# A change to a kernel

A Trainium2 kernel in Tile for eight cores. Each change is traced through the code before it is run; then its result is given, and at the end why.

## The inputs

From the reference program:

~~~python
kernel_name = 'mk_hybrid_d1_jaxref_r8_8b538b'
~~~

The reference program's inputs, by name, type and shape, before any split over the cores:

~~~text
L0_attn_a_x: bfloat16 [2, 1024, 128]
L0_attn_a_Wq: bfloat16 [128, 128]
L0_attn_a_Wk: bfloat16 [128, 128]
L0_attn_a_Wv: bfloat16 [128, 128]
L0_attn_a_Wo: bfloat16 [128, 128]
L0_attn_a_bo: bfloat16 [128]
L0_attn_b_Wq: bfloat16 [128, 128]
L0_attn_b_bq: bfloat16 [128]
L0_attn_b_Wk: bfloat16 [128, 128]
L0_attn_b_bk: bfloat16 [128]
L0_attn_b_Wv: bfloat16 [128, 128]
L0_attn_b_bv: bfloat16 [128]
L0_attn_b_Wo: bfloat16 [128, 128]
L0_attn_b_bo: bfloat16 [128]
L0_attn_b_gamma: bfloat16 [128]
L0_attn_b_beta: bfloat16 [128]
L0_ffn_router_w: bfloat16 [128, 8]
L0_ffn_router_b: bfloat16 [8]
L0_ffn_w1: bfloat16 [8, 128, 1024]
L0_ffn_w2: bfloat16 [8, 512, 128]
~~~

## The kernel

This version passes the check below. Parts that the changes do not touch are left out, as marked.

~~~python
import numpy as np
import concourse.bass as bass
from concourse import mybir
BF = mybir.dt.bfloat16
F32 = mybir.dt.float32
ACT = mybir.ActivationFunctionType
ALU = mybir.AluOpType
AX = mybir.AxisListType
ENG = mybir.EngineType
GROUPS = [list(range(8))]
P = 128
LNEXP = "natural_log_exp_and_others"
ISQ = float(1.0 / np.sqrt(8.0))
SHIFT = 1.15
C_ID, C_CAUSAL, C_SUB, C_C8, C_C448, C_E64, C_THR, C_TH3, C_IND, C_SEL, C_PW, C_SLOT, C_N = 0, 128, 256, 260, 268, 276, 284, 308, 332, 348, 364, 367, 373
def input_shard_spec():
    return {"L0_attn_a_x": ("core_a", None, None)}
def _const_table():
    k = np.arange(P)
    t = np.zeros((P, C_N), np.float32)
    t[:, C_ID:C_ID + 128] = np.eye(P)
    t[:, C_CAUSAL:C_CAUSAL + 128] = k[:, None] <= k[None, :]
# ... lines 23 to 29 left out
    t[:, C_THR:C_THR + 24] = np.tile(64.0 * np.arange(1, 4), 8)
    t[:, C_TH3:C_TH3 + 24] = np.repeat(np.arange(3), 8)
    t[:, C_IND:C_IND + 16] = k[:, None] // 8 == np.arange(16)[None, :]
    t[:, C_SLOT:C_SLOT + 6] = k[:, None] + 128 * np.arange(6)
    t[:, C_PW:C_PW + 3] = 8.0 ** np.arange(3)
    for g in range(4):
# ... lines 36 to 38 left out
def _core_table():
    t = np.zeros((4, P, 3), np.float32)
    c = np.arange(P) // 32
    for j in range(4):
        t[j, :, 0] = c < j
        t[j, :, 1] = -(c >= j).astype(np.float32)
        t[j, :, 2] = -256.0 * (4 - j) + 1e-5
    return t.reshape(4 * P, 3)
def kernel(tc, ins, outs):
    with tc.manual_schedule(engines={ENG.PE, ENG.Activation, ENG.DVE, ENG.Pool, ENG.SP}):
        _kernel(tc, ins, outs)
def _kernel(tc, ins, outs):
# ... lines 51 to 53 left out
    V, S, T, G = nc.vector, nc.scalar, nc.tensor, nc.gpsimd
    D = nc.sync
    const_d = nc.inline_tensor(_const_table())
    core_d = nc.inline_tensor(_core_table())
    with tc.sbuf_pool(name="w", bufs=1) as w, tc.sbuf_pool(name="act", bufs=1) as a, tc.sbuf_pool(name="rot", bufs=5) as rot, tc.sbuf_pool(name="rotu", bufs=9) as rotu:
        warm = w.tile([P, 512], BF, name="warm")
        V.memset(warm[:], 0.0)
        x_sb = w.tile([P, 8, P], BF, name="x_sb")
# ... lines 62 to 64 left out
        xo_sb = w.tile([P, 2, P], BF, name="xo_sb")
        D.dma_start(out=xo_sb[:], in_=x[0, bass.ds(jj * 256, 256), :].rearrange("(b p) c -> p b c", p=P))
        wa = w.tile([P, 4, P], BF, name="wa")
        cst = w.tile([P, C_N], F32, name="cst")
        S.dma_start(out=cst[:], in_=const_d[:, :])
        for i, n in ((0, "Wq"), (1, "Wk"), (3, "Wo"), (2, "Wv")):
            S.dma_start(out=wa[:, i, :], in_=ins["L0_attn_a_" + n][:, :])
        S.preload_act_table_set(LNEXP)
        ct = w.tile([P, 3], F32, name="ct")
        D.dma_start(out=ct[:], in_=core_d[bass.ds(jj * 128, 128), :])
        xr_sb = w.tile([P, 2, P], BF, name="xr_sb")
        D.dma_start(out=xr_sb[:], in_=x[0, bass.ds(jj * 256, 256), :].rearrange("(p b) c -> p b c", b=2))
        def bcast_row(name, key, n):
            t = w.tile([P, n], BF, name=name)
            D.dma_start(out=t[:], in_=ins[key][:].rearrange("(o n) -> o n", o=1).broadcast_to([P, n]))
            return t
        bo_a = bcast_row("bo_a", "L0_attn_a_bo", P)
        rw = w.tile([P, 8], BF, name="rw")
        D.dma_start(out=rw[:], in_=ins["L0_ffn_router_w"][:, :])
        rb = bcast_row("rb", "L0_ffn_router_b", 8)
        w1 = w.tile([P, 8, 1024], BF, name="w1")
        w2 = w.tile([P, 8, 4, P], BF, name="w2")
        w1o = [w.tile([P, 1024], BF, name="w1o%d" % q) for q in range(3)]
        w2o = [w.tile([P, 4, P], BF, name="w2o%d" % q) for q in range(3)]
# ... lines 89 to 91 left out
        wb = w.tile([P, 4, P], BF, name="wb")
        for i, n in enumerate(("Wq", "Wk", "Wv", "Wo")):
            D.dma_start(out=wb[:, i, :], in_=ins["L0_attn_b_" + n][:, :])
        bqr = w.tile([1, 4, 3, 32], BF, name="bqr")
        one_b = w.tile([1, 256], BF, name="one_b")
        bqc = w.tile([P, 1], BF, name="bqc")
# ... lines 98 to 100 left out
        bv = w.tile([P, 1], BF, name="bv")
# ... lines 102 to 104 left out
        bet = bcast_row("bet", "L0_attn_b_beta", P)
        ident = cst[:, C_ID:C_ID + 128]
        causal = cst[:, C_CAUSAL:C_CAUSAL + 128]
        sub = cst[:, C_SUB:C_SUB + 4]
# ... lines 109 to 113 left out
        eps = w.tile([P, 1], F32, name="eps")
        V.memset(eps[:], 1e-5)
        ones32 = w.tile([P, P], F32, name="ones32")
        V.memset(ones32[:], 1.0)
        at = a.tile([P, 2, 256], F32, name="at")
        V.memset(at[:, 1, 0:128], 0.0)
        xm = a.tile([P, 8, 129], F32, name="xm")
        V.memset(xm[:, :, 128:129], 1.0)
        ones_b = w.tile([P, 256], BF, name="ones_b")
        G.memset(ones_b[:], 1.0)
        ones24 = w.tile([P, 24], F32, name="ones24")
        G.memset(ones24[:], 1.0)
        scan = [a.tile([P, 25], F32, name="scan%d" % i) for i in range(2)]
        for i in range(2):
            G.memset(scan[i][:, 0:1], 0.0)
        kst = w.tile([P, 4, 1024], BF, name="kst")
        vst = w.tile([P, 8, 16, 17], BF, name="vst")
        slot_id = w.tile([P, 704], mybir.dt.float16, name="slot_id")
        G.iota(slot_id[:], pattern=[[1, 704]], base=0, channel_multiplier=0, allow_small_or_imprecise_dtypes=True)
        ident_b = w.tile([P, P], BF, name="ident_b")
        G.tensor_copy(ident_b[:], ident)
        ident_h = w.tile([P, P], mybir.dt.float16, name="ident_h")
        oh_z = {t: a.tile([P, 3, 8], BF, name="oh_" + t) for t in "123"}
        for t in "123":
            G.memset(oh_z[t][:, 0, :], 0.0)
        def warm_pe(ps, n):
            for _ in range(n):
                T.matmul(ps, warm[:, 0:128], warm[:, 0:ps.shape[-1]], start=True, stop=True)
        def rstd(var, tag, nb, scale=1.0, a=a):
            lnv = a.tile([P, nb], F32, name="lnv_" + tag)
            r = a.tile([P, nb], F32, name="r_" + tag)
            S.activation(lnv[:], var, ACT.Ln, bias=eps[:], scale=scale)
            S.activation(r[:], lnv[:], ACT.Exp, scale=-0.5)
            return r
        def stats2(srcs, tag):
            st = a.tile([P, 2, 6], F32, name="st_" + tag)
            mv = a.tile([P, 2, 2], F32, name="mv_" + tag)
            for b in range(2):
                V.bn_stats(st[:, b, :], srcs[b])
            for b in range(2):
                V.bn_aggr(mv[:, b, :], st[:, b, :])
            return mv
        def ln_apply(dst, src, mv, r, b):
            V.tensor_scalar(dst, src, mv[:, b, 0:1], r[:, b:b + 1], ALU.subtract, ALU.mult)
        rw32 = w.tile([P, 8], F32, name="rw32")
        csum = w.tile([P, 8], F32, name="csum")
        with tc.psum_pool(name="psA", bufs=1) as pa:
            wps = pa.tile([P, 512], F32, name="wps")
            warm_pe(wps, 8)
            st8 = a.tile([P, 8, 6], F32, name="st8")
            mean = a.tile([P, 8], F32, name="mean8")
            dm = a.tile([P, 8], F32, name="dm8")
            var = a.tile([P, 8], F32, name="var8")
# ... lines 167 to 171 left out
            V.scalar_tensor_tensor(dm[:], dm[:], 32.0, dm[:], ALU.mult, ALU.mult)
            V.tensor_scalar(mean[:], mean[:], 0.5, None, ALU.mult)
            V.tensor_tensor(var[:], var[:], dm[:], ALU.add)
            r8 = rstd(var[:], "x", 8, 1.0 / 128)
            mvo = stats2([xo_sb[:, 0, :], xo_sb[:, 1, :]], "o")
            a_ps = pa.tile([P, P], F32, name="a_ps")
            b_ps = pa.tile([P, P], F32, name="b_ps")
            ab = w.tile([P, 2, P], F32, name="ab")
            T.matmul(a_ps[:], wa[:, 0, :], wa[:, 1, :], start=True, stop=True)
            S.activation(ab[:, 0, :], a_ps[:], ACT.Copy, scale=0.01)
            ro = rstd(mvo[:, :, 1], "o", 2)
            tp = pa.tile([P, P], BF, name="woT_ps", tag="s_ps")
            T.transpose(tp[:], wa[:, 3, :], ident_b[:])
            woT = w.tile([P, P], BF, name="woT")
            warm_pe(wps[:], 3)
            wr = a.tile([P, 8], F32, name="wr8")
            V.tensor_scalar(wr[:], r8[:], ct[:, 0:1], None, ALU.mult)
            wn = a.tile([P, 8], F32, name="wn8")
            V.scalar_tensor_tensor(wn[:], mean[:], -1.0, wr[:], ALU.mult, ALU.mult)
            xon = a.tile([P, 2, P], F32, name="xon")
            def xon_part(q):
                V.tensor_scalar(xon[:, q, :], xo_sb[:, q, :], mvo[:, q, 0:1], ro[:, q:q + 1], ALU.subtract, ALU.mult)
            def xm_part(b):
                if b == 7:
                    G.tensor_scalar(xm[:, b, 0:128], x_sb[:, b, :], wr[:, b:b + 1], wn[:, b:b + 1], ALU.mult, ALU.add)
                elif b in (2, 5):
                    S.activation(xm[:, b, 0:128], x_sb[:, b, :], ACT.Identity, scale=wr[:, b:b + 1], bias=wn[:, b:b + 1])
                else:
                    V.tensor_scalar(xm[:, b, 0:128], x_sb[:, b, :], wr[:, b:b + 1], wn[:, b:b + 1], ALU.mult, ALU.add)
            m_ps = pa.tile([P, 129], F32, name="m_ps")
            def m_mm(b):
                T.matmul(m_ps[:], xm[:, b, 0:128], xm[:, b, :], start=(b == 0), stop=(b == 5))
            ur = a.tile([P, 8], F32, name="ur8")
            un = a.tile([P, 8], F32, name="un8")
            uh = a.tile([P, 2, 8], BF, name="uh8")
            uns = a.tile([P, 1], F32, name="uns")
            def s_mm(k):
                for b in range(8):
                    T.matmul(s_ps[:], x_sb[:, b, :], uh[:, k, b:b + 1], start=(k == 0 and b == 0), stop=False)
            s_ps = pa.tile([P, 1], F32, name="s_ps", tag="wps")
            G.tensor_scalar(ur[:], r8[:], ct[:, 1:2], None, ALU.mult)
            G.tensor_copy(uh[:, 0, :], ur[:])
            G.tensor_tensor(un[:], mean[:], ur[:], ALU.mult)
# ... lines 215 to 229 left out
            xoT_ps = pa.tile([P, 256], F32, name="xoT_ps")
            for b in range(2):
                T.transpose(xoT_ps[:, b * P:(b + 1) * P], xon[:, b, :], ident)
            T.matmul(b_ps[:], wa[:, 2, :], woT[:], start=True, stop=True)
            xoT = a.tile([P, 256], F32, name="xoT")
# ... lines 235 to 239 left out
            g_ps = pa.tile([P, 256], F32, name="g_ps")
            T.matmul(g_ps[:], ab[:, 0, :], xoT[:], start=True, stop=True)
            gT = a.tile([P, 256], F32, name="gT")
            S.copy(gT[:], g_ps[:])
            xv_ps = pa.tile([P, 2, P], F32, name="xv_ps")
# ... lines 245 to 248 left out
            xv = a.tile([P, 2, 129], F32, name="xv")
            G.memset(xv[:, :, 128:129], 1.0)
            S.copy(xv[:, :, 0:128], xv_ps[:])
            m_sb = a.tile([P, 129], F32, name="m_sb")
            S.copy(m_sb[:], m_ps[:])
            at_ps = [pa.tile([P, 256], F32, name="at_ps%d" % k, tag=("xoT_ps", "g_ps")[k]) for k in range(2)]
# ... lines 255 to 257 left out
            mb = a.tile([P, 129], F32, name="mb")
# ... lines 259 to 262 left out
            s_mm(1)
            T.matmul(s_ps[:], ones32[:], uns[:], start=False, stop=True)
            s_sb = a.tile([P, 1], F32, name="s_sb")
            V.tensor_copy(s_sb[:], s_ps[:])
            mb_ps = pa.tile([P, P], F32, name="mb_ps", tag="a_ps")
            T.matmul(mb_ps[:], m_sb[:, 0:128], ab[:, 1, :], start=True, stop=True)
            S.copy(mb[:, 0:128], mb_ps[:])
            y_ps = [pa.tile([P, 129], F32, name="y_ps%d" % b, tag=("b_ps", "xv_ps")[b]) for b in range(2)]
            for b in range(2):
                for k in range(2):
                    T.matmul(y_ps[b][:], at[:, k, b::2], xv[:, k, :], start=(k == 0), stop=False)
                T.matmul(y_ps[b][:, 0:128], s_sb[:].broadcast_to([P, P]), ab[:, 1, :], start=False, stop=False)
                T.matmul(y_ps[b][:], gT[:, b::2], mb[:], start=False, stop=True)
            cs_ps = pa.tile([P, 8], F32, name="cs_ps", tag="s_ps")
            T.matmul(cs_ps[:], ones32[:], rw32[:], start=True, stop=True)
            S.copy(csum[:], cs_ps[:])
            xob = a.tile([P, 2, P], F32, name="xob")
            for b in range(2):
                G.tensor_tensor(xob[:, b, :], xr_sb[:, b, :], bo_a[:], ALU.add)
            den = a.tile([P, 2], F32, name="den")
            x1 = a.tile([P, 2, P], F32, name="x1")
            st_x1 = a.tile([P, 2, 6], F32, name="st_x1")
            for b in range(2):
                V.tensor_scalar(den[:, b:b + 1], y_ps[b][:, 128:129], ct[:, 2:3], None, ALU.add)
                V.reciprocal(den[:, b:b + 1], den[:, b:b + 1])
                if b == 1:
                    V.bn_stats(st_x1[:, 0, :], x1[:, 0, :])
                V.scalar_tensor_tensor(x1[:, b, :], y_ps[b][:, 0:128], den[:, b:b + 1], xob[:, b, :], ALU.mult, ALU.add)
        ind_b = w.tile([P, 16], BF, name="ind_b")
        wqk = w.tile([P, 2, 4, 3, 32], BF, name="wqk")
        upper_b = w.tile([P, P], BF, name="upper_b")
        e64_b = w.tile([P, 4, 8], BF, name="e64_b")
        wo32 = w.tile([P, P], F32, name="wo32")
        sel_b = w.tile([16, 16], BF, name="sel_b")
        sub_b = w.tile([P, 4], BF, name="sub_b")
        wk2 = w.tile([P, P], F32, name="wk2")
        wkh = w.tile([P, 16], F32, name="wkh")
        fb = {}
        def early_consts():
            G.tensor_tensor(upper_b[:], causal, ident, ALU.subtract)
            G.tensor_copy(ident_h[:], ident)
            G.memset(e64_b[:, 0:2, :], 0.0)
            for k in range(2):
                G.tensor_scalar(e64_b[:, 2 + k, :], cst[:, C_E64:C_E64 + 8], 1.0 / 128, None, ALU.mult)
        def late_consts():
            for k in range(3):
                G.tensor_copy(wqk[:, 0, :, k, :], wb[:, 0, :].rearrange("p (g i) -> p g i", g=4))
                G.tensor_copy(wqk[:, 1, :, k, :], wb[:, 1, :].rearrange("p (g i) -> p g i", g=4))
            G.tensor_copy(bqs[:], bqc[:])
            G.tensor_copy(wo32[:], wb[:, 3, :])
            G.tensor_copy(sel_b[:], cst[0:16, C_SEL:C_SEL + 16])
        bob = a.tile([P, P], F32, name="bob")
        bqs = w.tile([P, 1], F32, name="bqs")
        G.memset(one_b[:], 1.0)
        def weight_consts(pf):
            ps = pf.tile([P, 149], F32, name="wc_ps", tag="b4")
            T.matmul(ps[:, 5:21], ones32[:], wkh[:], start=True, stop=True)
            T.matmul(ps[:, 21:149], bv[:].broadcast_to([P, P]), wb[:, 3, :], start=True, stop=True)
            return ps
        def weight_consts_evac(ps):
            V.scalar_tensor_tensor(ind_b[:], ps[:, 5:21], SHIFT * SHIFT, cst[:, C_IND:C_IND + 16], ALU.mult, ALU.mult)
            V.tensor_tensor(bob[:], ps[:, 21:149], bo_b[:], ALU.add)
        def ffn(xin, tag, hl, res, a=a, last=None, st=None):
            nk = 2 if hl else 1
            sc = scan[0 if hl else 1]
            with tc.psum_pool(name="psF" + tag, bufs=1, reuse_waits="tile") as pf, tc.psum_pool(name="psG" + tag, bufs=3, reuse_waits="tile") as pg:
                wps = pf.tile([P, 512], F32, name="wps", tag="b2")
                t_ps = [pf.tile([P, P], F32, name="t_ps%d" % b, tag=("b0", "b4")[b]) for b in range(2)]
                lg_ps = pf.tile([P, 2, 8], F32, name="lg_ps", tag="b1")
                rt_ps = pf.tile([P, 5, 8], F32, name="rt_ps", tag="b3")
                tT = a.tile([P, 2, P], F32, name="tT_" + tag)
                mv = a.tile([P, 2, 2], F32, name="mv_" + tag)
                for b in range(2):
                    T.transpose(t_ps[b][:], xin[b], ident)
                    S.copy(tT[:, b, :], t_ps[b][:])
                for b in range(2):
                    T.matmul(lg_ps[:, b, :], tT[:, b, :], rw32[:], start=True, stop=True)
                warm_pe(wps[:], 8)
                for b in range(2):
                    if b == 0 and st is not None:
                        continue
                    if st is None:
                        st = a.tile([P, 2, 6], F32, name="st_" + tag)
                    V.bn_stats(st[:, b, :], xin[b])
                for b in range(2):
                    V.bn_aggr(mv[:, b, :], st[:, b, :])
                r = rstd(mv[:, :, 1], tag, 2, a=a)
                lt = a.tile([P, 2, 8], F32, name="lt_" + tag)
                ng = a.tile([P, 2, 8], F32, name="ng_" + tag)
                mn = a.tile([P, 2], F32, name="mn_" + tag)
                key = a.tile([P, 2, 8], F32, name="key_" + tag)
                km = a.tile([P, 2], F32, name="km_" + tag)
                ohp = oh_z[tag]
                oh = ohp[:, 1:3, :]
                nmr = a.tile([P, 2], F32, name="nmr_" + tag)
                for b in range(2):
                    V.scalar_tensor_tensor(lt[:, b, :], csum[:], mv[:, b, 0:1], lg_ps[:, b, :], ALU.mult, ALU.subtract)
                for b in range(2):
                    V.scalar_tensor_tensor(ng[:, b, :], lt[:, b, :], r[:, b:b + 1], rb[:], ALU.mult, ALU.subtract)
                V.scalar_tensor_tensor(nmr[:], mv[:, :, 0], -1.0, r[:], ALU.mult, ALU.mult)
                xnf = a.tile([P, 2, P], F32, name="xnf_" + tag)
                xh = a.tile([P, nk, 2, P], BF, name="xh_" + tag)
                for b in range(2):
                    if hl:
                        S.activation(xnf[:, b, :], xin[b], ACT.Identity, scale=r[:, b:b + 1], bias=nmr[:, b:b + 1])
                        G.tensor_copy(xh[:, 0, b, :], xnf[:, b, :])
                        G.tensor_tensor(xh[:, 1, b, :], xnf[:, b, :], xh[:, 0, b, :], ALU.subtract)
                    else:
                        S.activation(xh[:, 0, b, :], xin[b], ACT.Identity, scale=r[:, b:b + 1], bias=nmr[:, b:b + 1])
                V.tensor_reduce(mn[:], ng[:], AX.X, ALU.min)
                for b in range(2):
                    V.scalar_tensor_tensor(key[:, b, :], ng[:, b, :], mn[:, b:b + 1], c8, ALU.is_equal, ALU.mult)
                V.tensor_reduce(km[:], key[:], AX.X, ALU.max)
                V.tensor_tensor(oh, key[:], km[:].unsqueeze(2).broadcast_to([P, 2, 8]), ALU.is_equal)
                ex = a.tile([P, 2, 8], F32, name="ex_" + tag)
                prob = a.tile([P, 2], F32, name="prob_" + tag)
                for b in range(2):
                    S.activation(ex[:, b, :], ng[:, b, :], ACT.Exp, scale=-1.0, bias=mn[:, b:b + 1], accum_out=prob[:, b:b + 1])
                S.preload_act_table(ACT.Silu)
                one = ones_b[:, 0:128]
                for b in range(2):
                    T.matmul(rt_ps[:, 0, :], one, oh[:, b, :], start=(b == 0), stop=(b == 1))
                twice = lambda t: t.unsqueeze(1).broadcast_to([P, 2, 2, 8])
                T.matmul(rt_ps[:, 1:5, :], one, e64_b[:], start=True, stop=False)
                T.matmul(rt_ps[:, 1:5, :], one, twice(ohp[:, 0:2, :]), start=False, stop=False)
                T.matmul(rt_ps[:, 1:5, :], upper_b[:], twice(oh), start=False, stop=True)
                warm_pe(wps[:], 5)
                ov = a.tile([P, 8, 3], F32, name="ov_" + tag)
                dd = a.tile([P, 8], F32, name="dd_" + tag)
                ohg = a.tile([P, 2, 8], F32, name="ohg_" + tag)
                pa_ = a.tile([P, 2, 8], F32, name="pa_" + tag)
                pb_ = a.tile([P, 2, 8], F32, name="pb_" + tag)
                sa = a.tile([P, 2], F32, name="sa_" + tag)
                sb = a.tile([P, 2], F32, name="sb_" + tag)
                disp = a.tile([P, 2, 704], BF, name="disp_" + tag)
                oc = a.tile([1, 3, 8], F32, name="oc_" + tag)
                oe = a.tile([1, 3], F32, name="oe_" + tag)
                op = a.tile([1, 3], F32, name="op_" + tag)
                oi = a.tile([1, 1], mybir.dt.int32, name="oi_" + tag)
                slot = a.tile([P, 2], mybir.dt.float16, name="slot_" + tag)
                def disp_part(b, lo, hi):
                    V.tensor_scalar(disp[:, b, lo:hi], slot_id[:, lo:hi], sb[:, b:b + 1], sa[:, b:b + 1], ALU.subtract, ALU.is_equal)
                V.tensor_tensor(ov[:], rt_ps[:, 0, :].unsqueeze(2).broadcast_to([P, 8, 3]), thr.rearrange("p (a b) -> p a b", a=8), ALU.is_gt)
                V.scalar_tensor_tensor(ohg[:], rt_ps[:, 1:3, :], 64.0, oh, ALU.is_ge, ALU.mult)
                V.tensor_tensor_scan(sc[:, 1:25], ones24[:], ov[:].rearrange("p a b -> p (a b)"), 0.0, ALU.mult, ALU.add)
                V.tensor_tensor(pa_[:], oh, rt_ps[:, 3:5, :], ALU.mult)
                V.scalar_tensor_tensor(dd[:], sc[:, 0:22:3], 64.0, c448, ALU.mult, ALU.add)
                V.tensor_tensor(oc[:], sc[0:1, 3:25:3].unsqueeze(1).broadcast_to([1, 3, 8]), th3[0:1].rearrange("p (a b) -> p a b", a=3), ALU.is_le)
                V.tensor_reduce(sa[:], pa_[:], AX.X, ALU.add)
                for b in range(2):
                    V.scalar_tensor_tensor(pb_[:, b, :], ohg[:, b, :], 1.0, dd[:], ALU.mult, ALU.mult, accum_out=sb[:, b:b + 1])
                V.tensor_reduce(oe[:], oc[:], AX.X, ALU.add)
                disp_part(0, 0, 256)
                V.scalar_tensor_tensor(op[:], oe[:], 7.0, cst[0:1, C_PW:C_PW + 3], ALU.min, ALU.mult)
                disp_part(1, 0, 256)
                with nc.allow_low_precision(reason="small integers"):
                    V.tensor_reduce(oi[:], op[:], AX.X, ALU.add)
# ... lines 420 to 424 left out
                for q, reg in enumerate(regs):
                    D.dma_start(out=w1o[q][:], in_=ins["L0_ffn_w1"][bass.ds(reg, 1)].rearrange("a c f -> c (a f)"))
                for q, reg in enumerate(regs if hl else regs[:1]):
                    D.dma_start(out=w2o[q][:], in_=ins["L0_ffn_w2"][bass.ds(reg, 1)].rearrange("a (k p) d -> p (a k) d", p=P))
                xs = a.tile([P, nk, 704], BF, name="xs_" + tag)
                xa_ps = [[(pg if k else pf).tile([P, 256], F32, name="xa_ps%d%d" % (k, q), tag="h_ps" if k else ("b4", "b2")[q]) for q in range(2)] for k in range(nk)]
                xb_ps = pf.tile([P, nk, 192], F32, name="xb_ps", tag="b3")
                for q in range(2):
                    for k in range(nk):
                        for b in range(2):
                            T.matmul(xa_ps[k][q][:], xh[:, k, b, :], disp[:, b, q * 256:(q + 1) * 256], start=(b == 0), stop=(b == 1))
                for q in range(2):
                    if hl:
                        S.copy(xs[:, 0, q * 256:(q + 1) * 256], xa_ps[0][q][:])
                        V.tensor_copy(xs[:, 1, q * 256:(q + 1) * 256], xa_ps[1][q][:])
                    elif q == 0:
                        S.copy(xs[:, 0, 0:256], xa_ps[0][0][:])
                    else:
                        V.tensor_copy(xs[:, 0, 256:512], xa_ps[0][1][:])
                def dispatch_overflow():
                    for k in range(nk):
                        for b in range(2):
                            T.matmul(xb_ps[:, k, :], xh[:, k, b, :], disp[:, b, 512:704], start=(b == 0), stop=(b == 1))
                    V.tensor_copy(xs[:, :, 512:704], xb_ps[:])
                dT = a.tile([P, 6, 2, P], BF, name="dT_" + tag)
                slots = a.tile([P, 2, P], mybir.dt.float16, name="slots_" + tag)
                sl_ps = pf.tile([P, 2, P], F32, name="sl_ps", tag="b0")
                def make_dT():
                    for b in range(2):
                        T.matmul(sl_ps[:, b, :], slot[:, b:b + 1].broadcast_to([P, P]), ident_h[:], start=True, stop=True)
                    S.copy(slots[:], sl_ps[:])
                    for c in range(6 if hl else 4):
                        G.tensor_scalar(dT[:, c, :, :], slots[:], cst[:, C_SLOT + c:C_SLOT + c + 1], None, ALU.is_equal)
                ovr = []
                if not hl:
                    pk_ = V.value_load(oi[0:1, 0:1], min_val=0, max_val=511)
                    ovr.extend(V.snap((pk_ >> (3 * i)) & 7) for i in range(3))
                def copy_w2(q):
                    V.tensor_copy(w2o[q][:], w2[:, bass.ds(ovr[q], 1), :, :].rearrange("p a b c -> p (a b) c"))
                yA_ps = {}
                u_of = {}
                def up_mm(j):
                    h_ps = pg.tile([P, 8, 64], F32, name="h_ps", tag="h_ps")
                    xsl = xs[:, :, j * 64:(j + 1) * 64]
                    for ch in range(8):
                        wt = w1[:, j, ch * P:(ch + 1) * P] if j < 8 else w1o[j - 8][:, ch * P:(ch + 1) * P]
                        for k in range(nk):
                            T.matmul(h_ps[:, ch, :], wt, xsl[:, k, :], start=(k == 0), stop=(k == nk - 1))
                    return h_ps
                u32_of = {}
                def up_act(j, h_ps):
                    si = rot.tile([P, 256], F32, name="si")
                    S.activation(si[:], h_ps[:, 0:4, :].rearrange("p a b -> p (a b)"), ACT.Silu)
                    u_of[j] = rotu.tile([P, nk, 256], BF, name="u%d" % nk)
                    gg = h_ps[:, 4:8, :].rearrange("p a b -> p (a b)")
                    if hl:
                        u32_of[j] = rot.tile([P, 256], F32, name="u32")
                        V.tensor_tensor(u32_of[j][:], si[:], gg, ALU.mult)
                    else:
                        V.tensor_tensor(u_of[j][:, 0, :], si[:], gg, ALU.mult)
                def split(j):
                    if hl:
                        S.copy(u_of[j][:, 0, :], u32_of[j][:])
                        V.tensor_tensor(u_of[j][:, 1, :], u32_of[j][:], u_of[j][:, 0, :], ALU.subtract)
                def down(c):
                    js = (2 * c, 2 * c + 1) if c < 5 else (10,)
                    yA_ps[c] = pf.tile([P, P], F32, name="yA_ps%d" % c, tag=("b2", "b0", "b1", "b3", "b2", "b0")[c])
                    for ch in range(4):
                        for k in range(nk):
                            for j in js:
                                wt = w2[:, j, ch, :] if j < 8 else w2o[j - 8][:, ch, :]
                                T.matmul(yA_ps[c][64 * (j % 2):64 * (j % 2) + 64, :], u_of[j][:, k, ch * 64:(ch + 1) * 64], wt,
                                         start=(ch == 0 and k == 0), stop=(ch == 3 and k == nk - 1))
                ys = a.tile([P, nk, 6, P], BF, name="ys_" + tag)
                def evac(c):
                    n = P if c < 5 else 64
                    S.copy(ys[0:n, 0, c, :], yA_ps[c][0:n, :])
                    if hl:
                        V.tensor_tensor(ys[0:n, 1, c, :], yA_ps[c][0:n, :], ys[0:n, 0, c, :], ALU.subtract)
                o_ps = []
                def combine(cs, first, last):
                    if first:
                        o_ps.extend((pg.tile([P, P], F32, name="o_ps0", tag="h_ps"), pf.tile([P, P], F32, name="o_ps1", tag="b4")) if not hl
                                    else (pg.tile([P, P], F32, name="o_ps0", tag="h_ps"), pf.tile([P, P], F32, name="o_ps1", tag="b1")))
                    for b in range(2):
                        n = 0
                        for c in cs:
                            rows = P if c < 5 else 64
                            for k in range(nk):
                                T.matmul(o_ps[b][:], dT[0:rows, c, b, :], ys[0:rows, k, c, :], start=(first and n == 0), stop=(last and n == nk * len(cs) - 1))
                                n += 1
                prev = None
                for j in range(11):
                    if j == 8 and not hl:
                        down(2)
                    h = up_mm(j)
                    up_act(j, h)
                    if prev is not None:
                        split(prev)
                    prev = j
                    if not hl and j in (6, 7):
                        copy_w2(j - 5)
                    if not hl and j in (3, 4):
                        V.tensor_scalar(dT[:, j + 1, :, :], slots[:], cst[:, C_SLOT + j + 1:C_SLOT + j + 2], None, ALU.is_equal)
                    if j == 1:
                        make_dT()
                        dispatch_overflow()
                        if hl:
                            late_consts()
                            G.memset(vst[:, :, :, 16:17], 1.0)
                    elif j == 4:
                        V.reciprocal(prob[:], prob[:])
                        if hl:
                            V.tensor_tensor(wk2[:], wb[:, 1, :], wb[:, 1, :], ALU.mult)
                    elif j == 5:
                        if hl:
                            V.tensor_reduce(wkh[:], wk2[:].rearrange("p (h d) -> p h d", h=16), AX.X, ALU.add)
                    elif j == 9 and hl:
                        wc = weight_consts(pf)
                    lag = 6 if hl else 4
                    if j >= lag and j % 2 == 0 and (hl or j < 8):
                        down((j - lag) // 2)
                    if not hl and j == 10:
                        down(3)
                    if j >= lag + 2 and j % 2 == 0:
                        evac((j - lag - 2) // 2)
                    if not hl and j == 10:
                        combine((0, 1), True, False)
                        evac(3)
                split(prev)
                if hl:
                    down(3)
                    evac(2)
                down(4)
                if hl:
                    evac(3)
                    combine((0, 1, 2), True, False)
                evac(4)
                down(5)
                if not hl:
                    combine((2,), False, False)
                combine((3,), False, False)
                evac(5)
                if hl:
                    weight_consts_evac(wc)
                S.preload_act_table_set(LNEXP)
                combine((4,), False, False)
                combine((5,), False, True)
                if hl:
                    warm_pe(pf.tile([P, 512], F32, name="wps2", tag="b2")[:], 6)
                if last is not None:
                    last()
                for b in range(2):
                    V.scalar_tensor_tensor(res[b], o_ps[b][:], prob[:, b:b + 1], xin[b], ALU.mult, ALU.add)
        early_consts()
        def tail(a, ctxn, cT_ps, o_ps, x3, wps, check=None):
            cT = a.tile([P, 2, P], F32, name="cT")
            st = a.tile([P, 2, 6], F32, name="st_Y")
            mv = a.tile([P, 2, 2], F32, name="mv_Y")
            lnv = a.tile([P, 2], F32, name="lnv_Y")
            r = a.tile([P, 2], F32, name="r_Y")
            x3g = a.tile([P, 2, P], F32, name="x3g")
            for b in range(2):
                T.matmul(o_ps[b], ident, xnb[:, b, :], start=True, stop=False)
            for b in range(2):
                T.transpose(cT_ps[b], ctxn[:, b, :], ident)
                S.copy(cT[:, b, :], cT_ps[b])
            for b in range(2):
                T.matmul(o_ps[b], cT[:, b, :], wo32[:], start=False, stop=True)
            for b in range(2):
                V.bn_stats(st[:, b, :], o_ps[b])
            for b in range(2):
                V.bn_aggr(mv[:, b, :], st[:, b, :])
            if check is not None:
                check()
            warm_pe(wps[:].rearrange("p a b -> p (a b)"), 6)
            S.activation(lnv[:], mv[:, :, 1], ACT.Ln, bias=eps[:])
            S.activation(r[:], lnv[:], ACT.Exp, scale=-0.5)
            for b in range(2):
                V.scalar_tensor_tensor(x3g[:, b, :], o_ps[b], mv[:, b, 0:1], gam[:], ALU.subtract, ALU.mult)
            for b in range(2):
                V.scalar_tensor_tensor(x3[:, b, :], x3g[:, b, :], r[:, b:b + 1], x2b[:, b, :], ALU.mult, ALU.add)
        x2 = a.tile([P, 2, P], F32, name="x2")
        ffn([x1[:, b, :] for b in range(2)], "1", True, [x2[:, b, :] for b in range(2)], st=st_x1)
        G.memset(kst[96:100, :, :], 1.0)
        ag = [a.tile([P, 8, 256], BF, name="ag%d" % k) for k in range(2)]
        qst = w.tile([P, 4, 4, 256], BF, name="qst")
        xn3 = a.tile([P, 2, P], F32, name="xn3")
        xT3 = [a.tile([P, 256], BF, name="xT3_%d" % k) for k in range(2)]
        x3 = a.tile([P, 2, P], F32, name="x3")
        okz = a.tile([P, 2, 16], F32, name="okz")
        okm = a.tile([P, 1], F32, name="okm")
        oki = a.tile([1, 1], mybir.dt.int32, name="oki")
        ctxn = a.tile([P, 2, P], F32, name="ctxn")
        xnb = a.tile([P, 2, P], F32, name="xnb")
        x2b = a.tile([P, 2, P], F32, name="x2b")
        rz = a.tile([P, 2, 16], F32, name="rz")
        with tc.psum_pool(name="psC", bufs=1, reuse_waits="tile") as psc, tc.sbuf_pool(name="pt", bufs=12) as ppt:
            def q_mask(g, s, eng):
                eng.tensor_scalar(qst[0:100, g, s, :], qrep[0:100, g, :], sub[0:100, s:s + 1], None, ALU.mult)
            def bank(name, tag, shape):
                return psc.tile(shape, F32, name=name, tag=tag)
            kps = []
            def k0_mm(i, ks=(0, 1)):
                for k in ks:
                    T.matmul(kps[i][0:96, :], wqk[:, 1, 0, :, :].rearrange("p a b -> p (a b)"),
                             ag[k][:, bass.ds(avT + i, 1), :].rearrange("p a b -> p (a b)"), start=(k == 0), stop=(k == 1))
            def k0_hi(i, copy):
                copy(kst[0:96, 0, i * 256:(i + 1) * 256], kps[i][0:96, :])
            def k0_lo(i, c0=0, c1=256):
                kk = kst[64:96, 0, i * 256 + c0:i * 256 + c1]
                V.tensor_tensor(kk, kps[i][64:96, c0:c1], kk, ALU.subtract)
# ... lines 637 to 639 left out
            def score(n, pool, tag):
                u0 = sum(sizes[:n])
                m = sizes[n]
                s_ps = pool.tile([P, m if n < 2 else 3, 512], F32, name="s_ps", tag=tag)
                pt = ppt.tile([P, 3, 512], BF, name="pt")
                for i in range(m):
                    u = units[u0 + i]
                    g, pr, kb = u // 16, u // 8 % 2, u % 8
                    T.matmul(s_ps[:, i, :], kst[0:100, g, kb * P:(kb + 1) * P],
                             qst[0:100, g, 2 * pr:2 * pr + 2, :].rearrange("p a b -> p (a b)"), start=True, stop=True)
                    where[u] = pt[:, i, :]
                return lambda: S.activation(pt[:, 0:m, :], s_ps[:, 0:m, :], ACT.Exp, scale=ISQ)
            with tc.psum_pool(name="psQ", bufs=1) as pq:
                mv = stats2([x2[:, 0, :], x2[:, 1, :]], "B")
                r = rstd(mv[:, :, 1], "B", 2)
                q_of = [pq.tile([P, 256], F32, name="q%d_ps" % g)[:] for g in range(3)]
                wps = pq.tile([P, 1, 512], F32, name="nq_ps", tag="s0")[:, 0, :]
                n_ps = wps[:, 0:256]
                kB = bank("k0_ps2", "B", [P, 2, 256])
                tq = pq.tile([P, 2, 512], F32, name="tq_ps", tag="s1")
                t_ps = tq[:, 0, 0:256]
                q_of.append(kB[:, 1, :])
                qf_ps = bank("qf_ps", "A", [P, 256])[:]
                warm_pe(wps, 2)
                for b in range(2):
                    ln_apply(xn3[:, b, :], x2[:, b, :], mv, r, b)
                    T.transpose(t_ps[:, b * P:(b + 1) * P], xn3[:, b, :], ident)
                for g in range(4):
                    T.matmul(q_of[g][0:96], bqr[0:1, g, :, :].rearrange("p a b -> p (a b)"), one_b[:], start=True, stop=False)
                with tc.collective(replica_groups=GROUPS, shared_outs=[ag[0][:], ag[1][:]], sems=2) as cc:
                    S.copy(xT3[0][:], t_ps)
# ... lines 671 to 676 left out
                qsq = a.tile([P, 256], BF, name="qsq")
                S.activation(qsq[:], qf_ps, ACT.Square, bias=bqs[:])
                def q_mm(g):
                    for k in range(2):
                        T.matmul(q_of[g][0:96], wqk[:, 0, g, :, :].rearrange("p a b -> p (a b)"), xT3[k][:], start=False, stop=(k == 1))
                q_mm(0)
                T.matmul(n_ps[0:16, :], ind_b[:], qsq[:], start=True, stop=True)
                for g in range(1, 4):
                    q_mm(g)
                lnc = a.tile([16, 256], F32, name="lnc")
                cc_b = a.tile([16, 256], BF, name="cc_b")
                S.activation(lnc[:], n_ps[0:16, :], ACT.Ln, bias=eps[0:16, :])
                S.activation(cc_b[:], lnc[:], ACT.Exp, scale=0.5)
                qrep = a.tile([P, 4, 256], BF, name="qrep")
                kA = bank("k0_ps0", "A", [P, 256])
# ... lines 692 to 694 left out
                def q_hi(g):
                    S.copy(qrep[0:100, g, :], q_of[g][0:100])
                def q_lo(g):
                    V.tensor_tensor(qrep[32:64, g, :], q_of[g][32:64], qrep[32:64, g, :], ALU.subtract)
# ... lines 699 to 706 left out
                k0_mm(0, (0,))
                warm_pe(wps, 2)
                k0_mm(0, (1,))
                k0_mm(1)
                k0_mm(2)
                warm_pe(wps, 1)
                k0_hi(0, S.copy)
                k0_hi(1, S.copy)
# ... lines 715 to 725 left out
                for g in range(4):
                    for s in range(4):
                        if g or s > 1:
                            q_mask(g, s, G)
                for b in range(2):
                    G.tensor_tensor(xnb[:, b, :], xn3[:, b, :], bob[:], ALU.add)
                    G.tensor_tensor(x2b[:, b, :], x2[:, b, :], bet[:], ALU.add)
            with tc.psum_pool(name="psS", bufs=2, reuse_waits="tile") as pss:
                k_cur = [None]
                def k_mm(g, i, ks=(0, 1)):
                    if ks[0] == 0:
                        k_cur[0] = bank("kg_ps", "B", [P, 512])
                    k_ps = k_cur[0]
                    for k in ks:
                        T.matmul(k_ps[0:96, :], wqk[:, 1, g, :, :].rearrange("p a b -> p (a b)"), ag[k][:, bass.ds(avT + 2 * i, 2), :],
                                 start=(k == 0), stop=(k == 1))
                    if ks[-1] == 0:
                        return
                    kk = kst[:, g, i * 512:(i + 1) * 512]
                    V.tensor_copy(kk[0:96], k_ps[0:96, :])
                    V.tensor_tensor(kk[64:96], k_ps[64:96, :], kk[64:96], ALU.subtract)
                def v_mm(half):
                    v_ps = bank("v_ps", "A", [P, 4, P])
                    for q in range(4):
                        kb = half * 4 + q
                        o = (kb % 2) * P
                        for k in range(2):
                            T.matmul(v_ps[:, q, :], ag[k][:, bass.ds(avT + kb // 2, 1), o:o + P].rearrange("p a b -> p (a b)"), wb[:, 2, :],
                                     start=(k == 0), stop=(k == 1))
                    ks = slice(half * 4, half * 4 + 4)
                    vp = v_ps[:].rearrange("p q (h d) -> p q h d", h=16)
                    V.tensor_copy(vst[:, ks, :, 0:8], vp)
                    V.tensor_tensor(vst[:, ks, :, 8:16], vp, vst[:, ks, :, 0:8], ALU.subtract)
                c_of = {}
                def pv(pair, s, qb, k0=0, k1=8, opened=False):
                    h = 2 * pair + s
                    for kb in range(k0, k1):
                        T.matmul(c_of[h, qb], where[8 * pair + kb][:, s * 256 + qb * P:s * 256 + (qb + 1) * P],
                                 vst[:, kb, h, :], start=(kb == 0 and not opened), stop=(kb == 7 and (not opened or s + qb == 2)))
                def ctx_part(cs, h0):
                    n = cs[0].shape[1]
                    hs = slice(h0, h0 + n)
                    cx = [rot.tile([P, 8, 8], F32, name="cx") for qb in range(2)]
                    for qb in range(2):
                        V.tensor_scalar(rz[:, qb, hs], cs[qb][:, :, 16], 1e-30, None, ALU.max)
                        V.tensor_reduce(cx[qb][:, 0:n, :], cs[qb][:, :, 0:16].rearrange("p h (t d) -> p h d t", t=2), AX.X, ALU.add)
                    V.reciprocal(rz[:, :, hs], rz[:, :, hs])
                    for qb in range(2):
                        V.tensor_tensor(ctxn[:, qb, :].rearrange("p (h d) -> p h d", h=16)[:, hs, :], cx[qb][:, 0:n, :],
                                        rz[:, qb, hs].unsqueeze(2).broadcast_to([P, n, 8]), ALU.mult)
                def c_bank(name, tag, qbs, h0, n):
                    t = bank(name, tag, [P, len(qbs), n, 17])
                    for i, qb in enumerate(qbs):
                        for h in range(n):
                            c_of[h0 + h, qb] = t[:, i, h, :]
                    return t
# ... lines 782 to 814 left out
                cl3 = clb[:, 0:68].rearrange("p (h d) -> p h d", h=4)
                warm_pe(clb[:], 2)
                T.matmul(clb[:, 0:68], warm[:, 0:P], warm[:, 0:68], start=True, stop=False)
                for s in range(2):
                    for qb in range(2):
# ... lines 820 to 824 left out
                rl = a.tile([P, 2, 2], F32, name="rl")
                cxl = a.tile([P, 4, 8], F32, name="cxl")
                V.tensor_scalar(rl[:].rearrange("p h q -> p (h q)"), cl3[:, :, 16], 1e-30, None, ALU.max)
                V.tensor_reduce(cxl[:], cl3[:, :, 0:16].rearrange("p h (t d) -> p h d t", t=2), AX.X, ALU.add)
                V.reciprocal(rl[:], rl[:])
# ... lines 830 to 832 left out
            with tc.psum_pool(name="psT", bufs=1, reuse_waits="tile") as pst:
                wps = pst.tile([P, 1, 512], F32, name="wpst")
                cT_ps = [pst.tile([P, 512], F32, name="cT_ps%d" % b)[:, 0:P] for b in range(2)]
                o_ps = [pst.tile([P, 512], F32, name="o_ps%d" % b)[:, 0:P] for b in range(2)]
                ok_ps = pst.tile([P, 512], F32, name="ok_ps")
                warm_pe(wps[:, 0, :], 1)
                V.tensor_scalar(okz[:], rz[:], 1e-30, None, ALU.is_ge)
                V.scalar_tensor_tensor(okz[:], rz[:], 9e29, okz[:], ALU.is_le, ALU.mult)
                V.tensor_reduce(okm[:], okz[:].rearrange("p a b -> p (a b)"), AX.X, ALU.min)
                def check():
                    okp = ok_ps[0:1, 0:1]
                    T.matmul(okp, okm[:], ones32[:, 0:1], start=True, stop=True)
                    V.tensor_copy(oki[:], okp)
                tail(a, ctxn, cT_ps, o_ps, x3, wps, check)
        xf = a.tile([P, 2, P], BF, name="xf")
        flag = []
        def load_ok():
            flag.append(nc.values_load(oki[0:1, 0:1], min_val=0, max_val=P))
        def attention_safe():
            with tc.sbuf_pool(name="safe", bufs=1) as a2, tc.sbuf_pool(name="safer", bufs=2) as r2:
                ctx2 = a2.tile([P, 2, P], F32, name="ctx2")
                x32 = a2.tile([P, 2, P], F32, name="x32")
                with tc.psum_pool(name="psX", bufs=2) as px:
                    for g in range(4):
                        for s in range(4):
                            for qb in range(2):
                                h = 4 * g + s
                                sx_ps = px.tile([P, 1024], F32, name="sx_ps")
# ... lines 861 to 863 left out
                                mxr = r2.tile([P, 1], F32, name="mxr")
                                V.tensor_reduce(mxr[:], sx_ps[:], AX.X, ALU.max)
                                V.tensor_scalar(mxr[:], mxr[:], -ISQ, None, ALU.mult)
                                pr_ = r2.tile([P, 1024], BF, name="pr")
                                S.activation(pr_[:], sx_ps[:], ACT.Exp, scale=ISQ, bias=mxr[:])
                                pt_ps = px.tile([P, 8, P], BF, name="ptx_ps")
                                for kb in range(8):
                                    T.transpose(pt_ps[:, kb, :], pr_[:, kb * P:(kb + 1) * P], ident_b[:])
                                ptr = r2.tile([P, 8, P], BF, name="ptr")
                                V.tensor_copy(ptr[:], pt_ps[:])
                                cx_ps = px.tile([P, 17], F32, name="cx_ps")
                                for kb in range(8):
                                    T.matmul(cx_ps[:], ptr[:, kb, :], vst[:, kb, h, :], start=(kb == 0), stop=(kb == 7))
                                rzr = r2.tile([P, 1], F32, name="rzr")
                                cxr = r2.tile([P, 8], F32, name="cxr")
                                V.reciprocal(rzr[:], cx_ps[:, 16:17])
                                V.tensor_reduce(cxr[:], cx_ps[:, 0:16].rearrange("p (t d) -> p d t", t=2), AX.X, ALU.add)
                                V.tensor_scalar(ctx2[:, qb, h * 8:h * 8 + 8], cxr[:], rzr[:], None, ALU.mult)
                with tc.psum_pool(name="psY", bufs=1) as py:
                    tail(a2, ctx2, [py.tile([P, P], F32, name="cX_ps%d" % b)[:] for b in range(2)], [py.tile([P, P], F32, name="oX_ps%d" % b)[:] for b in range(2)],
                         x32, py.tile([P, 1, 512], F32, name="wX_ps"))
                ffn([x32[:, b, :] for b in range(2)], "3", False, [xf[:, b, :] for b in range(2)], a=a2)
        ffn([x3[:, b, :] for b in range(2)], "2", False, [xf[:, b, :] for b in range(2)], last=load_ok)
        with tc.If(flag[0] < P):
            attention_safe()
        fin = a.tile([P, 8, 256], BF, name="fin")
# ... lines 890 to 898 left out
~~~

## The check

Each version is built for the chip and then run in the instruction-level simulator with its race detector on. The run must end, and the outputs must be finite and agree with the reference within bounds. A version can fail by a data race, a semaphore race, a deadlock, NaN or inf, wrong values, a read of memory that it has not written, or a refusal by the build. The simulator fills memory that was never written with NaN and refuses most reads of bytes that still belong to an earlier tile. Tile gives a tile its slot at its first write; tiles of one tag take their slots in the order in which the code first writes them, while other ready work may be reordered; a deadlock over slots is found when the kernel is built.

## Change 1, to the kernel above

~~~diff
--- before.py
+++ after.py
@@ -379,6 +379,9 @@
                 for b in range(2):
                     S.activation(ex[:, b, :], ng[:, b, :], ACT.Exp, scale=-1.0, bias=mn[:, b:b + 1], accum_out=prob[:, b:b + 1])
                 S.preload_act_table(ACT.Silu)
+                if not hl:
+                    xp = a.tile([P, P], F32, name="xp_" + tag)
+                    G.tensor_scalar(xp[:], xin[1], prob[:, 1:2], None, ALU.mult)
                 one = ones_b[:, 0:128]
                 for b in range(2):
                     T.matmul(rt_ps[:, 0, :], one, oh[:, b, :], start=(b == 0), stop=(b == 1))
@@ -504,14 +507,14 @@
                 o_ps = []
                 def combine(cs, first, last):
                     if first:
-                        o_ps.extend((pg.tile([P, P], F32, name="o_ps0", tag="h_ps"), pf.tile([P, P], F32, name="o_ps1", tag="b4")) if not hl
+                        o_ps.extend((pg.tile([P, P], F32, name="o_ps0", tag="h_ps"), o1_ps) if not hl
                                     else (pg.tile([P, P], F32, name="o_ps0", tag="h_ps"), pf.tile([P, P], F32, name="o_ps1", tag="b1")))
                     for b in range(2):
                         n = 0
                         for c in cs:
                             rows = P if c < 5 else 64
                             for k in range(nk):
-                                T.matmul(o_ps[b][:], dT[0:rows, c, b, :], ys[0:rows, k, c, :], start=(first and n == 0), stop=(last and n == nk * len(cs) - 1))
+                                T.matmul(o_ps[b][:], dT[0:rows, c, b, :], ys[0:rows, k, c, :], start=(first and n == 0 and (hl or b == 0)), stop=(last and n == nk * len(cs) - 1))
                                 n += 1
                 prev = None
                 for j in range(11):
@@ -522,6 +525,9 @@
                     if prev is not None:
                         split(prev)
                     prev = j
+                    if not hl and j == 2:
+                        o1_ps = pf.tile([P, P], F32, name="o_ps1", tag="b4")
+                        T.matmul(o1_ps[:], ident, xp[:], start=True, stop=False)
                     if not hl and j in (6, 7):
                         copy_w2(j - 5)
                     if not hl and j in (3, 4):
@@ -567,15 +573,18 @@
                 evac(5)
                 if hl:
                     weight_consts_evac(wc)
-                S.preload_act_table_set(LNEXP)
+                if hl:
+                    S.preload_act_table_set(LNEXP)
                 combine((4,), False, False)
                 combine((5,), False, True)
                 if hl:
                     warm_pe(pf.tile([P, 512], F32, name="wps2", tag="b2")[:], 6)
                 if last is not None:
                     last()
-                for b in range(2):
+                for b in range(2 if hl else 1):
                     V.scalar_tensor_tensor(res[b], o_ps[b][:], prob[:, b:b + 1], xin[b], ALU.mult, ALU.add)
+                if not hl:
+                    S.activation(res[1], o_ps[1][:], ACT.Copy, scale=prob[:, 1:2])
         early_consts()
         def tail(a, ctxn, cT_ps, o_ps, x3, wps, check=None):
             cT = a.tile([P, 2, P], F32, name="cT")
~~~

### Trace

1. The hunks, in order.
   - Hunk 1 (`if not hl:` after the Silu preload) adds `xp`, an SBUF F32 `[128,128]` tile, 512 bytes per partition, in pool `a` (`a2` for tag "3"). Pool engine writes it from `xin[1]` and `prob[:, 1:2]`.
   - Hunk 2a: `combine` takes `o1_ps` instead of allocating `o_ps1` in tag "b4" when `hl` is false.
   - Hunk 2b: `start` becomes false for b = 1 in the non-`hl` case.
   - Hunk 3: at j == 2, non-`hl`, `o_ps1` (pool `pf`, tag "b4") is allocated and seeded with `ident` times `xp`, `start=True, stop=False`.
   - Hunk 4a: the LNEXP preload at the end of `ffn` is kept only for `hl`.
   - Hunk 4b: the last vector op runs only for b = 0 when not `hl`; `res[1]` comes from a ScalarE Copy with scale `prob[:, 1:2]`.

2. Arithmetic. `prob` after the two Exp instructions is the sum of exp(mn − ng), call it Z, since `accum_out=prob[:, b:b + 1]`. At j == 4, `V.reciprocal(prob[:], prob[:])` turns it to 1/Z in place. Old: res = o/Z + x. New for b = 1: (x·Z + o)/Z. These agree if `xp` uses Z and the final Copy uses 1/Z. The rounding is that of fp32, and Z is at least 1 because the largest term is exp(0), and at most 8. Each branch is the same value within fp32 rounding, and the output of tags "2" and "3" is `xf` in BF.

3. Does `xp` read Z, or could it read 1/Z? The read `G.tensor_scalar(xp[:], xin[1], prob[:, 1:2], ...)` stands in the code after the Exp that writes `prob[:, 1:2]` and before the reciprocal at j == 4. Tile tracks read-after-write and write-after-read through tile access history, so Pool waits for ScalarE's Exp, and the reciprocal waits for Pool. The final Copy follows the reciprocal in the code and takes a wait on VectorE. Column 0 of `prob` is used only by the remaining vector op, also after the reciprocal. Right values on both sides.

4. Operand rules for `xp`. `xin[1]` is `x3[:, 1, :]` or `x32[:, 1, :]`, both SBUF; `prob` is SBUF; `xp` is SBUF. The Trainium skill's PSUM page forbids GpSimd any PSUM operand, and none is here. Shapes are `[128,128]`, `[128,1]`, `[128,128]`, all F32. `x3` is fully written by the last loop of `tail`, b = 0 and 1, so no unwritten byte is read. Space growth is 512 bytes in each pool; no total can be formed.

5. Slot of tag "b4" in the non-`hl` call. The uses in order are: `t_ps[1]` ("b0","b4"), read by `S.copy(tT[:, 1, :], ...)`; `xa_ps[0][0]` from ("b4","b2")[q], read by `S.copy(xs[:, 0, 0:256], xa_ps[0][0][:])`; then `o_ps1`. `wc_ps` also bears "b4", but only under `elif j == 9 and hl`. At j == 2 the dispatch copies are already in the code, ahead of the loop, so `xa_ps[0][0]` is released by an earlier ScalarE copy. From j = 2 to the end, is "b4" wanted by another tile? `sl_ps` is "b0", `xb_ps` is "b3", and `yA_ps` runs b2, b0, b1, b3, b2, b0. None is "b4". Holding the bank longer therefore blocks nobody. Pool `pf` has tags b0 to b4, five banks, `pg` three: eight, as before.

6. Could the new wait close a cycle? At j = 2 TensorE waits for `xp` and for the ScalarE copy of `xa_ps[0][0]`. Pool's `xp` precedes `make_dT`'s Pool work (j == 1) in program order and needs only ScalarE's Exp, which needs `ng` and `mn`, which need `lg_ps`, already issued on TensorE. VectorE's reciprocal at j = 4 waits for the same Pool instruction. Nothing upstream of `xp` depends on TensorE work at or after j = 2. `o_ps0` still takes "h_ps" at `combine((0, 1), True, False)` in the same order among the `up_mm` tiles. No cycle.

7. Accumulation bits. The seed with `start=True` writes columns 0 to 127 on 128 partitions, setting the bits after clearing the bank. The PSUM page of the Trainium skill says a matmul without `first_mm` adds where the bit is set. Does any other group open in this bank in between? Step 5 shows it belongs to `o_ps1` alone, so no second `start` clears it. `combine((0,1),True,False)` at j = 10: b = 0, n = 0 has start True on `o_ps0`; b = 1, n = 0 has start False and adds onto the seed. `(2,)`, `(3,)`, `(4,)` add; `(5,)` has `last` and n == 0 == 1·1 − 1, so stop is True for both. With c = 5, `rows` is 64, a contraction size only; the output is still 128 partitions.

8. Mixed dtypes in the group: the seed is F32 by F32, the rest bf16 by bf16, each instruction with matched operands, all accumulating as fp32 in PSUM. `ident` transposed is `ident`, so the seed is `xp` exactly as laid out: row token, column channel, the same as `dT` columns b giving rows of `o_ps[b]`. `s_ps` already mixes bf16 `uh` matmuls with an F32 `ones32` matmul, which shows the builder takes such a group.

9. Python names. `o1_ps` is a local of `ffn` bound at j == 2 and captured by `combine`; the first `combine` for non-`hl` is at j == 10. With `hl` the conditional expression takes the other tuple and never evaluates `o1_ps`. `xp` likewise is only named under `not hl`. For `hl`, `(hl or b == 0)` is True, so start is unchanged, and `range(2)` keeps both outputs. Tag "1" is untouched.

10. The last Copy. The source is PSUM F32, the destination `xf[:, 1, :]` bf16 in SBUF, the scale an SBUF `[128,1]` F32. The ScalarE page states that scale may be a per-partition pointer operand. Does Copy take one? The table page says ids such as Copy get special operand handling without saying that a pointer scale is refused; the general formula covers it, and bias stays default as in `S.activation(ab[:, 0, :], a_ps[:], ACT.Copy, scale=0.01)`. A small doubt remains. VectorE reads the bank of `o_ps0` in "h_ps" and ScalarE that of "b4": different banks, no collision.

11. Removed preload. What needs LNEXP afterwards? In the main path after tag "2" comes the final Copy; the ScalarE page says copy is in every set. In `attention_safe` (partly left out) comes Exp, then Ln in `tail`. Would they run against the Silu set? The ScalarE page says a compiler pass puts a load before every activation that needs one. The branch runs only when `flag[0] < P`. Tag "3" also ends on Silu, so both paths reach the join in the same state. Lines 890 to 898 are left out, and nothing is assumed of them.

12. Weighing. No race, cycle or unwritten read was found. The riskiest new access is the seeded accumulation into "b4", closed by the list of "b4" users and by `start=(first and n == 0 and (hl or b == 0))`. The residual doubts are the pointer scale on Copy and the act-table load in the branch. The forecast is that the version passes.

Verdict before the run: it passes the check (chance of passing: 87 in 100).

### Result

The version passed the check.

## Why change 1 passed

A near version deadlocked:

~~~text
concourse.bass_interp.DeadlockException: Deadlock detected!
Tile xa_ps00_1764 (needed by I-1767, InstMatmult from kernel.py::441) is waiting for a slot of tag 'b4' of pool 'psF2' (bufs=1); all of that tag's slots are held by o_ps1_1718.
If the tiles on a line above must be live at the same time, raise bufs= for their tag or give some of them another tag.
Core 0, ins I-1768, InstMatmult from kernel.py::441 deadlocked waiting for instruction I-1767, InstMatmult from kernel.py::441 to start in instruction I-1768
Core 0, ins I-1769, InstMatmult from kernel.py::441 deadlocked waiting for instruction I-1768, InstMatmult from kernel.py::441 to start in instruction I-1769
[cut]
~~~

From that version to this one:

~~~diff
--- before.py
+++ after.py
@@ -390,8 +390,5 @@
                 T.matmul(rt_ps[:, 1:5, :], one, twice(ohp[:, 0:2, :]), start=False, stop=False)
                 T.matmul(rt_ps[:, 1:5, :], upper_b[:], twice(oh), start=False, stop=True)
-                warm_pe(wps[:], 5 if hl else 4)
-                if not hl:
-                    o1_ps = pf.tile([P, P], F32, name="o_ps1", tag="b4")
-                    T.matmul(o1_ps[:], ident, xp[:], start=True, stop=False)
+                warm_pe(wps[:], 5)
                 ov = a.tile([P, 8, 3], F32, name="ov_" + tag)
                 dd = a.tile([P, 8], F32, name="dd_" + tag)
@@ -529,4 +526,7 @@
                         split(prev)
                     prev = j
+                    if not hl and j == 2:
+                        o1_ps = pf.tile([P, P], F32, name="o_ps1", tag="b4")
+                        T.matmul(o1_ps[:], ident, xp[:], start=True, stop=False)
                     if not hl and j in (6, 7):
                         copy_w2(j - 5)
~~~

Tag "b4" of pool `psF2` has `bufs=1`, so its tiles take the single slot in the order in which the code first writes them. The place most easily broken is where `o_ps1` is first written, because it keeps the slot until the last read, `S.activation(res[1], o_ps[1][:], ACT.Copy, scale=prob[:, 1:2])`.

In the passing version that first write, `T.matmul(o1_ps[:], ident, xp[:], start=True, stop=False)`, stands under `if not hl and j == 2`. By then `t_ps1` and `xa_ps00`, the earlier "b4" tiles, have had their last readers in the code, among them `S.copy(xs[:, 0, 0:256], xa_ps[0][0][:])`. No later non-`hl` tile asks for "b4": `wc_ps` is made only under `elif j == 9 and hl`.

The near version wrote the seed just after the routing matmuls, before the `xa_ps` matmuls. Its message says `xa_ps00_1764` waits for tag 'b4' while `o_ps1_1718` holds all its slots. `o_ps1` could be released only after the combine matmuls, which need `xs`, hence `xa_ps00`: a cycle. The deciding rule comes from the code's tags and `bufs=1`, the stated first-write slot rule and the message. That version gives no program, so nothing reaches a chip.

The seeded sum also holds: no second `start=True` hits that bank, since b = 1 has `start` false when not `hl`.

The trace in hindsight. The forecast was right. Step 5 decided it: it listed the "b4" users in order, `t_ps1`, `xa_ps00`, `o_ps1`, and found `xa_ps00` read before j == 2 and no later claimant. The near version's message confirms that this order is what matters. Step 6 added that nothing upstream of `xp` waits on later TensorE work. Recounted: Z lies between 1 and 8, eight banks are used (five tags in `pf`, three buffers in `pg`), and `stop` at c = 5 is 1·1 − 1 = 0. The pass settles that the builder and simulator accept a pointer scale on Copy; on a chip this is not run. Whether `attention_safe` ran is not shown, so its table load is not settled. No step rested on left-out lines.

To carry over. When a PSUM accumulator in a `bufs=1` tag is first written earlier than before, list every tile of that tag: an earlier first write that precedes another tile its own completion depends on deadlocks the build.
